# A change to a kernel

A Trainium2 kernel in Tile. Each change is traced through the code before it is run; then its result is given, and at the end why.

## The inputs

From the reference program:

~~~python
kernel_name = 'mk_adj_preln_d1_adj_768_5037e4'
def setup_inputs(seed: int = 0):
    np.random.seed(seed)
    _w = jnp.asarray
    def _rec_inputs():
        import jax
        import jax.numpy as jnp
        _gk = jax.random.key(seed)
        x = -0.001003 + 1 * jax.random.normal(jax.random.fold_in(_gk, 1), (64, 256, 768), jnp.float32)
        _a = jax.random.bernoulli(jax.random.fold_in(_gk, 2), 0.015625, (64, 256, 256))
        adj = _a.astype(jnp.int32)
        return x, adj
    x, adj = _rec_inputs()
    def _L0_gnn_setup():
        import jax, jax.numpy as jnp
        import numpy as np
        B, L, H = (8, 256, 768)
        R = 128
        NUM_REL = 80
        NUM_BASE = NUM_REL // 2
        key = jax.random.key(seed)
        ks = jax.random.split(key, 12)
        s = 0.02
        E = jax.random.normal(ks[3], (NUM_REL, R), jnp.float32) * s
        E = E.at[0].set(0.0)
        return {'hidden_states': jax.random.normal(ks[0], (B, L, H), jnp.float32), 'heads': jax.random.randint(ks[1], (B, L, L), 0, 2), 'rels': jax.random.randint(ks[2], (B, L, L), 0, NUM_BASE), 'E': E, 'Wadj': jax.random.normal(ks[4], (H, H), jnp.float32) * s, 'badj': jnp.zeros((H,), jnp.float32), 'Wrev': jax.random.normal(ks[5], (H, H), jnp.float32) * s, 'brev': jnp.zeros((H,), jnp.float32), 'Wself': jax.random.normal(ks[6], (H, H), jnp.float32) * s, 'bself': jnp.zeros((H,), jnp.float32), 'Wr': jax.random.normal(ks[7], (H, R), jnp.float32) * s, 'br': jnp.zeros((H,), jnp.float32), 'Wrr': jax.random.normal(ks[8], (H, R), jnp.float32) * s, 'brr': jnp.zeros((H,), jnp.float32)}
    _L0_gnn_all = _L0_gnn_setup()
    _L0_gnn_in = {k: v for k, v in _L0_gnn_all.items() if k in ('E', 'Wadj', 'badj', 'Wrev', 'brev', 'Wself', 'bself', 'Wr', 'br', 'Wrr', 'brr', )}
    del _L0_gnn_all
    return {
        "x": x,
        "adj": adj,
        "L0_gnn_E": _L0_gnn_in["E"],
        "L0_gnn_Wadj": _L0_gnn_in["Wadj"],
        "L0_gnn_badj": _L0_gnn_in["badj"],
        "L0_gnn_Wrev": _L0_gnn_in["Wrev"],
        "L0_gnn_brev": _L0_gnn_in["brev"],
        "L0_gnn_Wself": _L0_gnn_in["Wself"],
        "L0_gnn_bself": _L0_gnn_in["bself"],
        "L0_gnn_Wr": _L0_gnn_in["Wr"],
        "L0_gnn_br": _L0_gnn_in["br"],
        "L0_gnn_Wrr": _L0_gnn_in["Wrr"],
        "L0_gnn_brr": _L0_gnn_in["brr"],
    }
~~~

## The kernel

This version passes the check below. Parts that the changes do not touch are left out, as marked.

~~~python
from contextlib import ExitStack
import concourse.bass as bass
import concourse.tile as tile
from concourse import mybir
from concourse.bass import ts
from concourse.masks import make_identity
from concourse._compat import with_exitstack
F32 = mybir.dt.float32
F32R = mybir.dt.float32r
BF16 = mybir.dt.bfloat16
I32 = mybir.dt.int32
AF = mybir.ActivationFunctionType
ALU = mybir.AluOpType
AX = mybir.AxisListType
P = 128
EPS = 1e-5
NMEAN, RSTD, RDEG, RRDEG = 8, 9, 10, 11
STEP = 4096.0
LOWER = 1.0 - 2.0**-13
PRODUCTS = {
    5: ("b0+b1", "+10"),
    7: ("a1+a2", "+22"),
# ... lines 23 to 29 left out
    6: ("a0+a2+b2", "+01 -20"),
    4: ("b2", "+21 -11 -20"),
    14: ("a0+a1+b0+b1", "-02"),
    12: ("a0+a2+b0+b2", "-01"),
    13: ("a0", "-00 +20 +02"),
    1: ("b0", "-00 +10 +01"),
}
LEFT1 = {
    "b0+b1": ("b0", ALU.add, "b1", "t0"),
    "b2-a1": ("b2", ALU.subtract, "a1", "t1"),
    "a1+b1": ("a1", ALU.add, "b1", "t2"),
    "a1+b0+b1": ("a1+b1", ALU.add, "b0", "b0"),
    "a0+a1+b0+b1": ("a0", ALU.add, "a1+b0+b1", "b1"),
    "a2+b2": ("a2", ALU.add, "b2", "a2"),
}
LEFT2 = {
    "a0+a2": ("a0", ALU.add, "a2", "a0"),
    "a1+a2": ("a1", ALU.add, "a2", "a1"),
    "a0+a2+b2": ("a0+a2", ALU.add, "b2", "a2"),
    "b1+b2": ("b1", ALU.add, "b2", "b1"),
    "a0+a2+b0+b2": ("b0", ALU.add, "a0+a2+b2", "a0+a2"),
}
ROWS = ((0, 1, None), (1, 2, None), (0, None, 2), (0, 2, 0), (1, None, 1), (1, 1, 0))
PARTS1 = {
# ... lines 54 to 60 left out
    "14": (14, "y", 2, ((-1, 0, 2),)),
    "2": (2, "z", 0, ((1, 0, 1),)),
    "3": (3, "w", 1, ((1, 1, 2),)),
    "13": (13, "y", 3, ((-1, 0, 0),)),
}
PARTS2 = {
# ... lines 67 to 75 left out
    "12": (12, "x", 4, ((-1, 1, 1),)),
    "1": (1, "x", 5, ((-1, 1, 0),)),
}
FIRST = """
o0 o1 adj xt W10 W22 adj' x' W12 W02 statistics0 statistics1 degrees0 degrees1 tokens spread rows1 row1 normalise0 normalise1 second0 second1 left
W11 W00 W20 W21 W01 row0 u0 u1 u2 u3 u4 u5 w5 storeX b0+b1* a1+b1 a1+b0+b1 w8 degrees0' degrees1' adj''
statistics0' statistics1' tokens' self0 self1 relu xt' storeXs b2-a1 w3 w11 rows2 normalise0' normalise1'
o1' 5 8 spread' w13 w14 rows3 a0+a1+b0+b1 11 second0' 14 w10 3 second1' w2 x'' 13 10
a2+b2 left' self0' self1' degrees0'' degrees1'' u0' statistics0'' statistics1'' tokens''
2 u1' out1 o0' relu' u2' u3' adj''' xt'' spread'' u4' u5' storeX' storeXs' normalise0'' normalise1'' second0'' b2-a1' b0+b1' second1'' x'''
a1+b1' a1+b0+b1' out0
"""
SECOND = """
o1' 10a left' self0' self1' degrees0'' degrees1'' u0' 5a 10 statistics0'' statistics1'' tokens'' u1' 5 8
relu' u2' u3' a0+a1+b0+b1 11a 14 a2+b2 adj''' 11 u4' xt'' 2 spread'' u5' 3 normalise0'' normalise1''
out1 o0' 13 storeX' storeXs' second0'' b2-a1' b0+b1' second1'' x''' s10' s5' a1+b1' a1+b0+b1' out0
"""
STEP1 = """
left' degrees0'' u1' self0' 10a u2' 5a statistics0'' self1' u0' 5 statistics1'' 10 s11 degrees1'' adj''' o1' u3' relu' 8 11a u4' tokens'' u5' a0+a1+b0+b1 xt'' 11 normalise1'' b2-a1' spread'' storeX' storeXs' second1'' a2+b2 14 b0+b1' s10' 3 normalise0'' second0'' a1+b1' 2 13 x''' out0 a1+b0+b1' out1 o0' s5'
"""
LAST1 = """
10a sweep2 load^ 5a 10 5 o0^ load^^ V22 V20 V11 s11 V01 V21 flag a0+a2^ a1+a2^ a0+a2+b2^ b1+b2^ v7 v9 v15 a0+a1+b0+b1 8 V00 a2+b2 11a 14 11 V10 v6 2 v4 3 v1 out1 13 v12 out0
"""
FIRST2 = """
o1 o0' load'' tokT 9 a0+a2+b0+b2 a0+a2' a1+a2' a0+a2+b2' b1+b2' 15 7 6 s9' 4 s7' 12 out0 o1' s15' 9a' 1 out1
"""
SECOND2 = """
o0' load'' tokT a0+a2+b0+b2 a0+a2' a1+a2' a0+a2+b2' b1+b2' 7a 9 15 7 6 s9' 4 s7' 12 out0 o1' s15' 9a' 1 out1
"""
STEP2 = """
7a a0+a2+b0+b2 a1+a2' b1+b2' a0+a2' 9 s4 15a 7 6 load'' s9' 15 4a tokT 12 s7' o0' 4 out0 s15' 9a' a0+a2+b2' 1 out1 o1'
"""
PLACES1 = {
    5: (0, 12, 13), 10: (1, 8, 9), 8: (2,), 11: (3, 10, 11), 14: (4,), 3: (5,), 13: (6,), 2: (7,),
    "10": (0,), "02": (4,), "12": (3,), "00": (6,), "21": (7,), "22": (8,), "11": (9,), "20": (10,), "01": (11,),
}
PLACES2 = {
    7: (8, 3, 4), 9: (9, 10, 11), 15: (1, 7, 5), 6: (12,), 4: (13, 6, 14), 12: (0,), 1: (2,),
    "22": (8,), "20": (9,), "11": (1,), "21": (13,), "01": (0,), "00": (2,), "10": (3,),
}
IN_WORDS = {5: 2, 10: 3, 11: 4, 9: 1, 7: 1, 15: 2, 4: 2}
@with_exitstack
def kernel_body(
# ... lines 119 to 121 left out
    x_t: bass.AP,
    adj: bass.AP,
    e_t: bass.AP,
    wadj_t: bass.AP,
# ... lines 126 to 131 left out
):
    nc = tc.nc
    B, L, H = x.shape
    NREL = e_t.shape[1]
    NBASE = NREL // 2
    C = L // P
    F = H // P
    HO = H // 2
    NB = H // 3
    NROW = 5
    x_v = x.rearrange("b (c p) d -> b p c d", p=P)
    xt_v = x_t.rearrange("b (f p) i -> b p f i", p=P)
    adj_v = adj.rearrange("b (c p) s j -> b p c s j", p=P)
    out_v = out.rearrange("b (c p) d -> b p c d", p=P)
    const = ctx.enter_context(tc.tile_pool(name="const", bufs=1))
    ident = const.tile([P, P], F32, name="ident")
    make_identity(nc, ident)
    ones = const.tile([P, 1], F32, name="ones")
    nc.vector.memset(ones, 1.0)
    half = const.tile([P, C], F32, name="half")
    nc.vector.memset(half, -0.5)
    others = const.tile([P, B, C], F32, name="others")
    flag = const.tile([1, 1], I32, name="flag")
    def main_path(main: ExitStack):
        first_sweep, first_banks = ExitStack(), ExitStack()
        pool1 = main.enter_context(tc.tile_pool(name="pool1", bufs=1))
        pool2 = main.enter_context(tc.tile_pool(name="pool2", bufs=2))
        pool3 = main.enter_context(tc.tile_pool(name="pool3", bufs=3))
        dram = main.enter_context(tc.tile_pool(name="dram", bufs=3, space=bass.MemoryType.DRAM))
        kept = main.enter_context(tc.tile_pool(name="kept", bufs=1, space=bass.MemoryType.DRAM))
        ps = main.enter_context(tc.tile_pool(name="ps", bufs=1, space=bass.MemoryType.PSUM))
        first1 = first_sweep.enter_context(tc.tile_pool(name="first1", bufs=1))
        first2 = first_sweep.enter_context(tc.tile_pool(name="first2", bufs=2))
        ps1 = first_banks.enter_context(tc.tile_pool(name="ps1", bufs=1, space=bass.MemoryType.PSUM))
        ps2 = first_banks.enter_context(tc.tile_pool(name="ps2", bufs=2, space=bass.MemoryType.PSUM))
        second = {}
        rows = pool1.tile([P, len(ROWS), NB], F32R, name="rows")
        hilo = first1.tile([P, 2, C, H], F32R, name="hilo")
        xT = first1.tile([P, F, L], F32, name="xT")
        tok = [pool1.tile([P, C, NROW], F32, name=f"tok{i}") for i in range(2)]
        cols = [pool1.tile([P, C, 64], F32, name=f"cols{i}") for i in range(2)]
        W, words = {}, {}
        def place(i, dtype, name):
            pool = second["pool"] if i == 14 else pool1
            return pool.tile([P, F, NB], dtype, tag=f"w{i}", name=name)
        def load_block(places, name):
            W[name] = place(places[name][0], F32, f"w{name}")
            v = (wadj_t, wrev_t, wself_t)[int(name[0])].rearrange("(f p) o -> p f o", p=P)
            nc.sync.dma_start(W[name], v[:, :, ts(int(name[1]), NB)])
# ... lines 181 to 208 left out
        def split_right(places, n):
            first, diff = (place(i, F32R, f"w{n}_{i}") for i in places[n][1:])
            nc.scalar.activation(first, W[n], AF.Copy, scale=LOWER)
            nc.vector.tensor_tensor(diff, W[n], first.bitcast(F32), op=ALU.subtract)
            others = place(places[n][0], F32R, f"w{n}_others")
            nc.scalar.activation(others, diff.bitcast(F32), AF.Copy, scale=STEP)
            nc.vector.scalar_tensor_tensor(
                diff, first.bitcast(F32), -1.0 / STEP, diff.bitcast(F32), op0=ALU.mult, op1=ALU.add
            )
            words[n] = first, others, diff
        def top_copy(b, name, of):
            top = ps.tile([P, H], F32, tag="top", name=f"top_{name}_{b}")
            nc.scalar.activation(top.rearrange("p (f i) -> p f i", i=of.shape[-1]), of, AF.Copy)
            return top
        made = [0]
        def split_left(b, n):
            value = S[b]["L"][PRODUCTS[n][0]]
            sets = 3 if "banks1" in second else 2
            tags = [("l00", "l01", "l02"), ("l10", "l11", "l12"), ("t0", "t1", "t2")][made[0] % sets]
            made[0] += 1
            first, others, diff = (
                pool1.tile([P, F, P], F32R, tag=tag, name=f"{tag}_{n}_{b}") for tag in tags
            )
            nc.scalar.activation(first, value, AF.Copy, scale=LOWER)
            top = top_copy(b, n, first.bitcast(F32)).rearrange("p (f i) -> p f i", f=F)
            nc.vector.tensor_tensor(others, value, top, op=ALU.subtract)
            nc.vector.scalar_tensor_tensor(diff, others.bitcast(F32), -STEP, top, op0=ALU.mult, op1=ALU.add)
            words[b, n] = first, others, diff
        R = {}
        def load_rows():
            sizes = {"full": len(ROWS) * NB, "brow": H, "pick": 2 * P, "eT": NREL}
            work = pool2.tile([P, sum(sizes.values())], F32, tag="X", name="rows_work")
            wr = pool2.tile([P, 2, H], F32, tag="Xs", name="rows_wr")
            at = 0
            for n, size in sizes.items():
                R[n] = work[:, at : at + size]
                at += size
            for k in range(2):
                R[f"wr{k}"] = wr[:, k, :]
            nc.gpsimd.memset(work[:, : at - NREL], 0.0)
            R["full"] = R["full"].rearrange("p (k n) -> p k n", n=NB)
            R["pick"] = R["pick"].rearrange("p (k n) -> p k n", n=P)
            brow = R["brow"]
            nc.sync.dma_start(R["eT"], e_t)
            nc.sync.dma_start(R["wr0"], wr_t)
            nc.sync.dma_start(R["wr1"], wrr_t)
            for q in range(4):
                nc.sync.dma_start(brow[q * 32 : q * 32 + NROW, :], bias)
        def prepare_rows():
            eT, brow, pick = (R[n] for n in ("eT", "brow", "pick"))
            wr = R["wr0"], R["wr1"]
            for k, at in ((0, 1), (1, NBASE + 1)):
                to = pick[:, k, :].rearrange("p (q r) -> p q r", q=4)[:, :, 3 + k]
                nc.scalar.activation(to, eT[:, at : at + 1].to_broadcast([P, 4]), AF.Copy)
            for n in range(2):
                pr = ps2.tile([P, 512], F32, tag="pa", name=f"pr{n}")
                for k in range(2):
                    nc.tensor.matmul(pr[:, :HO], pick[:, k, :], wr[k][:, ts(n, HO)], start=(k == 0), stop=(k == 1))
                nc.vector.tensor_add(brow[:, ts(n, HO)], brow[:, ts(n, HO)], pr[:, :HO])
        def place_rows():
            brow, full = R["brow"], R["full"]
            hi = place(12, F32R, "rows_hi")
            for c in range(C):
                at = slice(c * 64, (c + 1) * 64)
                for k, (of, plus, minus) in enumerate(ROWS):
                    if of == c and minus is None:
                        nc.scalar.activation(full[at, k, :], brow[at, ts(plus, NB)], AF.Copy)
                    elif of == c and plus is None:
                        nc.scalar.activation(full[at, k, :], brow[at, ts(minus, NB)], AF.Copy, scale=-1.0)
                    elif of == c:
                        nc.gpsimd.tensor_tensor(
                            full[at, k, :], brow[at, ts(plus, NB)], brow[at, ts(minus, NB)], op=ALU.subtract
                        )
            nc.scalar.activation(hi, full, AF.Copy)
            nc.gpsimd.tensor_tensor(rows, full, hi.bitcast(F32), op=ALU.subtract)
            for q in (0, 2):
                at = slice(q * 32, (q + 1) * 32)
                nc.scalar.activation(rows[at], hi[at].bitcast(F32), AF.Copy)
        S = [{} for _ in range(B)]
        def load_x(b):
            s = S[b]
            s["x"] = first1.tile([P, C, H], F32, tag="x", name=f"x_{b}")
            nc.sync.dma_start(s["x"], x_v[b])
        def load_adj(b):
            s = S[b]
            s["adj"] = first1.tile([P, C, 2, L], I32, tag="adj", name=f"adj_{b}")
            nc.sync.dma_start(s["adj"], adj_v[b])
        def load_xt(b):
            nc.sync.dma_start(xT, xt_v[b])
        def load_sums(b, c, sweep):
            s = S[b]
            s["o", c] = pool3.tile([P, H], F32, tag="o", name=f"o{sweep}_{c}_{b}")
            nc.sync.dma_start(s["o", c], x_v[b][:, c, :] if sweep == 1 else s["sums"][:, c, :])
        def store_sums(b, c, sweep):
            s = S[b]
            if sweep == 1 and "sums" not in s:
                s["sums"] = kept.tile([P, C, H], F32, name=f"sums_{b}")
            to = s["sums"] if sweep == 1 else out_v[b]
            nc.sync.dma_start(to[:, c, :], s["o", c])
        def degrees(b, c):
            s = S[b]
            t = tok[b % 2]
            if c == 0:
                s["a"] = first2.tile([P, C, 2, L], F32R, tag="a", name=f"a_{b}")
                s["squares"] = first2.tile([P, C], F32, tag="squares", name=f"squares_{b}")
            for k in range(2):
                nc.scalar.activation(
                    s["a"][:, c, k, :], s["adj"][:, c, k, :], AF.Copy, accum_out=t[:, c, 4 - k : 5 - k]
                )
            junk = first1.tile([P, L], BF16, tag="junk", name=f"junk_{b}_{c}")
            nc.scalar.activation(junk, s["adj"][:, c, 1, :], AF.Square, accum_out=s["squares"][:, c : c + 1])
        def statistics(b, c):
            s = S[b]
            if c == 0:
                s["stats"] = first2.tile([P, C, 2, 6], F32, tag="stats", name=f"stats_{b}")
            for n in range(2):
                nc.vector.bn_stats(s["stats"][:, c, n, :], (s["o", c] if b == 0 else s["x"][:, c, :])[:, ts(n, HO)])
            nc.vector.bn_aggr(cols[b % 2][:, c, NMEAN : RSTD + 1], s["stats"][:, c, :, :])
        def token_values(b):
            s = S[b]
            t, v = tok[b % 2], cols[b % 2]
            nc.gpsimd.tensor_scalar(v[:, :, RSTD], v[:, :, RSTD], EPS, None, op0=ALU.add)
            nc.gpsimd.tensor_tensor(v[:, :, RSTD], v[:, :, RSTD], half, op=ALU.pow)
            nc.gpsimd.tensor_scalar(v[:, :, NMEAN], v[:, :, NMEAN], -1.0, None, op0=ALU.mult)
            nc.gpsimd.tensor_tensor(others[:, b, :], s["squares"], t[:, :, 3], op=ALU.subtract)
            nc.gpsimd.tensor_scalar(t[:, :, 0:2], t[:, :, 3:5], 0.0, None, op0=ALU.is_gt)
            nc.gpsimd.tensor_scalar(v[:, :, RDEG : RRDEG + 1], t[:, :, 3:5], 1.0, None, op0=ALU.max)
            nc.vector.reciprocal(v[:, :, RDEG : RRDEG + 1], v[:, :, RDEG : RRDEG + 1])
            to = v.rearrange("p c (k r) -> p c k r", k=2)[:, :, :, :NROW]
            nc.gpsimd.tensor_copy(to, t.unsqueeze(2).to_broadcast([P, C, 2, NROW]))
        def spread(b):
            s = S[b]
            v = cols[b % 2]
            pt = ps1.tile([P, P], F32, tag="pt", name=f"pt_{b}")
            nc.tensor.transpose(pt, v.rearrange("p c k -> p (c k)"), ident)
            line = pool2.tile([P, P], F32, tag="line", name=f"line_{b}")
            nc.scalar.activation(line, pt, AF.Copy)
            s["row"] = first1.tile([P, 4, L], F32, tag="row", name=f"row_{b}")
            if b > 0:
                d = dram.tile([4, C, P], F32, tag="d", name=f"d_{b}")
                for c in range(C):
                    nc.sync.dma_start(d[:, c, :], line[c * 64 + NMEAN : c * 64 + RRDEG + 1, :])
                nc.sync.dma_start(
                    s["row"].rearrange("p k i -> p (k i)"), d.rearrange("k c p -> (k c p)").partition_broadcast(P)
                )
            s["tokT"] = pool3.tile([P, P], F32R, tag="tokT", name=f"tokT_{b}")
            nc.scalar.activation(s["tokT"], line, AF.Copy)
            s["line"] = kept.tile([P, P], F32, name=f"kept_line_{b}")
            nc.sync.dma_start(s["line"], line)
        def row_first(k):
            pb = ps2.tile([P, 512], F32, tag="pa", name=f"pb{k}")
            for m in range(2):
                for c in range(C):
                    col = cols[0][:, c, NMEAN + 2 * k + m : NMEAN + 2 * k + m + 1]
                    nc.tensor.matmul(
                        pb[:, m * L + c * P : m * L + (c + 1) * P], col.to_broadcast([P, P]), ident, start=True, stop=True
                    )
            nc.scalar.activation(S[0]["row"][:, 2 * k : 2 * k + 2, :].rearrange("p k i -> p (k i)"), pb, AF.Copy)
        def normalise(b, c):
            s = S[b]
            v = cols[b % 2]
            if b == 0 and c == 0:
                s["x"] = place(13, F32, "x_0").rearrange("p f n -> p (f n)").rearrange("p (c h) -> p c h", c=C)
            hx = s["x"][:, c, :]
            if b == 0:
                nc.vector.tensor_scalar(hx, s["o", c], v[:, c, NMEAN : NMEAN + 1], 0.0, op0=ALU.add, op1=ALU.max)
            else:
                nc.scalar.activation(hx, hx, AF.Relu, bias=v[:, c, NMEAN : NMEAN + 1])
            nc.scalar.activation(hilo[:, 0, c, :], hx, AF.Copy, scale=v[:, c, RSTD : RSTD + 1])
        def second_half(b, c):
            rstd = cols[b % 2][:, c, RSTD : RSTD + 1]
            first = hilo[:, 0, c, :].bitcast(F32)
            top = first if b == 0 else top_copy(b, f"h{c}", first.unsqueeze(1))
            nc.vector.scalar_tensor_tensor(
                hilo[:, 1, c, :], S[b]["x"][:, c, :], rstd, top, op0=ALU.mult, op1=ALU.subtract
            )
        def new_left(b, sweep):
            s = S[b]
            pools = (second["pool"], second["pool"]) if sweep == 2 and b % 3 == 1 else (pool2, pool2)
            s["X"] = pools[0].tile([P, F, 2, L], F32, tag="X", name=f"X{sweep}_{b}")
            s["Xs"] = pools[1].tile([P, F, L], F32, tag="Xs", name=f"Xs{sweep}_{b}")
            s["L"] = {f"{'ab'[c]}{k}": s["X"][:, :, k, ts(c, P)] for c in range(C) for k in range(2)}
            s["L"] |= {f"{'ab'[c]}2": s["Xs"][:, :, ts(c, P)] for c in range(C)}
        def store_left(b, n):
            many = 2 if n == "X" else 1
            s = S[b]
            s["kept_" + n] = kept.tile([P, F, many, L], F32, name=f"kept_{n}_{b}")
            nc.scalar.dma_start(s["kept_" + n], s[n] if many > 1 else s[n].unsqueeze(2))
        def load_left(b):
            s = S[b]
            new_left(b, 2)
            nc.scalar.dma_start(s["X"], s["kept_X"])
            nc.scalar.dma_start(s["Xs"], s["kept_Xs"][:, :, 0, :])
            s["line2"] = pool2.tile([P, P], F32, tag="line", name=f"line2_{b}")
            nc.sync.dma_start(s["line2"], s["line"])
        def self_features(b, k):
            row = S[b]["row"]
            parts = ((0, F // 2), (F // 2, F)) if b == 0 else ((0, F),)
            for (f0, f1), eng in zip(parts, (nc.gpsimd, nc.vector)):
                v = xT[:, f0:f1, :]
                op = (ALU.add, ALU.mult)[k]
                eng.tensor_tensor(v, v, row[:, k : k + 1, :].to_broadcast([P, f1 - f0, L]), op=op)
        def relu_features(b):
            nc.scalar.activation(S[b]["Xs"], xT, AF.Relu)
        def aggregate(b, f):
            s = S[b]
            pa = ps2.tile([P, 512], F32, tag="pa", name=f"pa_{b}_{f}")
            k = 0
            for c in range(C):
                for part in range(2):
                    nc.tensor.matmul(
                        pa, hilo[:, part, c, ts(f, P)], s["a"][:, c, :, :].rearrange("p s i -> p (s i)"),
                        start=(k == 0), stop=(k == 2 * C - 1),
                    )
                    k += 1
            nc.vector.tensor_mul(
                s["X"][:, f, :, :].rearrange("p s i -> p (s i)"), pa, s["row"][:, 2:4, :].rearrange("p s i -> p (s i)")
            )
        def combine_left(b, name, eng=None):
            L = S[b]["L"]
            x, op, y, home = {**LEFT1, **LEFT2}[name]
            if home in L:
                L[name] = L[home]
            else:
                L[name] = pool1.tile([P, F, P], F32, tag=home, name=f"{name}_{b}")
            (eng or nc.gpsimd).tensor_tensor(L[name], L[x], L[y], op=op)
        def product_first(b, n, bank):
            l, r = words[b, n], words[n]
            for k in range(2):
                for f in range(F):
                    nc.tensor.matmul(
                        bank, l[k][:, f, :], r[k][:, f, :], start=(k == 0 and f == 0), stop=(k == 1 and f == F - 1)
                    )
            nc.scalar.activation(bank, bank, AF.Copy, scale=1.0 + 1.0 / STEP)
        def product(b, n, bank, start, row=None):
            if (b, n) in words:
                l, r, start = words[b, n][2], words[n][2], False
            else:
                l, r = S[b]["L"][PRODUCTS[n][0]], W[n]
            for f in range(F):
                nc.tensor.matmul(
                    bank, l[:, f, :], r[:, f, :], start=(start and f == 0), stop=(row is None and f == F - 1),
                    skip_group_check=not start,
                )
            if row is not None:
                nc.tensor.matmul(bank, S[b]["tokT"], rows[:, row, :], start=False, stop=True, skip_group_check=not start)
        def add_out(b, bank, sign, c, n, many=1):
            o = S[b]["o", c][:, n * NB : (n + many) * NB]
            if many > 1:
                o = o.rearrange("p (k n) -> p k n", k=many)
                bank = bank.unsqueeze(1).to_broadcast([P, many, NB])
            if sign > 0:
                nc.vector.tensor_add(o, o, bank)
            else:
                nc.vector.tensor_sub(o, o, bank)
        def multiply(b, n, name, row, reads, sweep):
            banks = S[b].setdefault(f"banks{sweep}", {})
            if reads is None and (b, n) not in words:
                return
            start = name not in banks
            if start:
                if name == "y" or name == "x" and b % 2:
                    pool, tag = ps, "y"
                elif name == "x":
                    pool, tag = second["banks1"], "x"
                else:
                    pool, tag = ps2 if sweep == 1 else second["banks3"], "q"
                banks[name] = pool.tile([P, 512], F32, tag=tag, name=f"{name}{sweep}_{b}")[:, :NB]
            if reads is None:
                product_first(b, n, banks[name])
                return
            product(b, n, banks[name], start, row)
            for read in reads:
                add_out(b, banks[name], *read)
        def flag_others():
            total = pool1.tile([P, 1], F32, name="total")
            nc.vector.tensor_reduce(total, others.rearrange("p b c -> p (b c)"), AX.X, ALU.add)
            pf = ps1.tile([P, P], F32, tag="pt", name="pf")
            nc.tensor.matmul(pf[:1, :1], total, ones[:, :1], start=True, stop=True)
            nc.vector.tensor_scalar(flag, pf[:1, :1], 1.0, None, op0=ALU.min)
        def change_sweep():
            first_sweep.close()
            second["pool"] = main.enter_context(tc.tile_pool(name="second", bufs=1))
        def tok_rows(b):
            s = S[b]
            s["tokT"] = pool3.tile([P, P], F32R, tag="tokT", name=f"tokT2_{b}")
            nc.scalar.activation(s["tokT"], s["line2"], AF.Copy)
        once = {
            "rows1": load_rows, "rows2": prepare_rows, "rows3": place_rows, "sweep2": change_sweep, "flag": flag_others,
        }
        of_sample = {
            "adj": load_adj, "x": load_x, "xt": load_xt, "tokens": token_values, "spread": spread,
            "left": lambda b: new_left(b, 1), "relu": relu_features,
            "storeX": lambda b: store_left(b, "X"), "storeXs": lambda b: store_left(b, "Xs"),
            "load": load_left, "tokT": tok_rows,
        }
        of_part = {
            "degrees": degrees, "statistics": statistics, "normalise": normalise, "second": second_half,
            "self": self_features, "u": aggregate, "row": lambda b, k: row_first(k),
        }
        def run(order, M, sweep, parts, places):
            for item in order.split():
                name = item.rstrip("'^")
# ... lines 512 to 552 left out
        second["banks1"] = main.enter_context(tc.tile_pool(name="second1", bufs=1, space=bass.MemoryType.PSUM))
        second["banks3"] = main.enter_context(tc.tile_pool(name="second3", bufs=4, space=bass.MemoryType.PSUM))
        for t in range(B):
            run(FIRST2 if t == 0 else SECOND2 if t == 1 else STEP2, t, 2, PARTS2, PLACES2)
    def general_path(sub: ExitStack):
        pool1 = sub.enter_context(tc.tile_pool(name="g1", bufs=1))
        psum = sub.enter_context(tc.tile_pool(name="gp", bufs=2, space=bass.MemoryType.PSUM))
        w_sb = [pool1.tile([P, F, H], F32, name=f"g_w{i}") for i in range(3)]
        for t, src in zip(w_sb, (wadj_t, wrev_t, wself_t)):
            nc.sync.dma_start(t, src.rearrange("(f p) o -> p f o", p=P))
        brow = pool1.tile([NROW, H], F32, name="g_brow")
        nc.sync.dma_start(brow, bias)
        eT = pool1.tile([P, NREL], F32, name="g_eT")
        nc.sync.dma_start(eT, e_t)
        wide = pool1.tile([P, P], F32, name="g_ones")
        nc.vector.memset(wide, 1.0)
        ew = pool1.tile([NREL, 2, H], F32, name="g_ew")
        for s, src in enumerate((wr_t, wrr_t)):
            w = pool1.tile([P, H], F32, name=f"g_wr{s}")
            nc.sync.dma_start(w, src)
            for n in range(2):
                pe = psum.tile([P, 512], F32, tag="po", name=f"g_pe{s}{n}")
                nc.tensor.matmul(pe[:NREL, :HO], eT, w[:, ts(n, HO)], start=True, stop=True)
                nc.vector.tensor_copy(ew[:, s, ts(n, HO)], pe[:NREL, :HO])
        with tc.For_i(0, B, 1) as b:
            x_sb = pool1.tile([P, C, H], F32, name="g_x")
            nc.sync.dma_start(x_sb, x_v[b])
            adj_sb = pool1.tile([P, C, 2, L], I32, name="g_adj")
            nc.sync.dma_start(adj_sb, adj_v[b])
            val = pool1.tile([P, C, 2, L], F32, name="g_val")
            nc.vector.tensor_copy(val, adj_sb)
            stats = pool1.tile([P, C, 2, 6], F32, name="g_stats")
            mv = pool1.tile([P, C, 2], F32, name="g_mv")
            h = pool1.tile([P, C, H], F32, name="g_h")
# ... lines 587 to 597 left out
            tok = pool1.tile([P, C, NROW], F32, name="g_tok")
# ... lines 599 to 605 left out
            tokT = pool1.tile([NROW, L], F32, name="g_tokT")
            for c in range(C):
                pt = psum.tile([P, 512], F32, tag="pt", name=f"g_pt{c}")
                nc.tensor.transpose(pt[:NROW, :P], tok[:, c, :], ident)
                nc.vector.tensor_copy(tokT[:, ts(c, P)], pt[:NROW, :P])
            pd = psum.tile([P, 512], F32, tag="pt", name="g_pd")
# ... lines 612 to 615 left out
            rdeg = pool1.tile([P, 2 * L], F32, name="g_rdeg")
# ... lines 617 to 619 left out
            left = pool1.tile([P, F, 3, L], F32, name="g_left")
            for f in range(F):
                pa = psum.tile([P, 512], F32, tag="pt", name=f"g_pa{f}")
# ... lines 623 to 628 left out
                ph = psum.tile([P, 512], F32, tag="po", name=f"g_ph{f}")
# ... lines 630 to 632 left out
            junk = pool1.tile([P, L], F32, name="g_junk")
            idx = pool1.tile([P, C, 2, L], F32, name="g_idx")
# ... lines 635 to 642 left out
            sums = pool1.tile([P, NREL], F32, name="g_sums")
            sumsT = pool1.tile([NREL, 2, L], F32, name="g_sumsT")
            for s in range(2):
                for c in range(C):
# ... lines 647 to 651 left out
                    ps = psum.tile([P, 512], F32, tag="pt", name=f"g_ps{s}{c}")
                    nc.tensor.transpose(ps[:NREL, :P], sums, ident)
                    nc.vector.tensor_copy(sumsT[:, s, ts(c, P)], ps[:NREL, :P])
            for c in range(C):
                for n in range(2):
# ... lines 657 to 659 left out
                    po = psum.tile([P, 512], F32, tag="po", name=f"g_po{c}{n}")
# ... lines 661 to 673 left out
_PRE = "L0_gnn_"
_TRANSPOSED = ("E", "Wadj", "Wrev", "Wself", "Wr", "Wrr")
_ROWS = ("badj", "brev", "bself", "br", "brr")
def kernel(**inputs):
# ... lines 678 to 682 left out
    x, adj = _np.asarray(inputs["x"]), _np.asarray(inputs["adj"])
# ... lines 684 to 692 left out
    for name, a in given.items():
        a = _np.ascontiguousarray(a)
        arrays[f"in_{name}_dram"] = a
        args.append(nc.dram_tensor(f"in_{name}_dram", a.shape, _mybir.dt.from_np(a.dtype), kind="ExternalInput").ap())
    args.append(nc.dram_tensor("out_0_dram", x.shape, _mybir.dt.float32, kind="ExternalOutput").ap())
# ... lines 698 to 702 left out
~~~

## The check

Each version is built for the chip and then run in the instruction-level simulator with its race detector on. The run must end, and the outputs must be finite and agree with the reference within bounds. A version can fail by a data race, a semaphore race, a deadlock, NaN or inf, wrong values, a read of memory that it has not written, or a refusal by the build. The simulator fills memory that was never written with NaN and refuses most reads of bytes that still belong to an earlier tile. Tile gives a tile its slot at its first write; tiles of one tag take their slots in the order in which the code first writes them, while other ready work may be reordered; a deadlock over slots is found when the kernel is built.

## Change 1, to the kernel above

~~~diff
--- before.py
+++ after.py
@@ -36,7 +36,7 @@
 }
 LEFT1 = {
     "b0+b1": ("b0", ALU.add, "b1", "t0"),
-    "b2-a1": ("b2", ALU.subtract, "a1", "t1"),
+    "b2-a1": ("b2", ALU.subtract, "a1", "t0"),
     "a1+b1": ("a1", ALU.add, "b1", "t2"),
     "a1+b0+b1": ("a1+b1", ALU.add, "b0", "b0"),
     "a0+a1+b0+b1": ("a0", ALU.add, "a1+b0+b1", "b1"),
@@ -49,6 +49,7 @@
     "b1+b2": ("b1", ALU.add, "b2", "b1"),
     "a0+a2+b0+b2": ("b0", ALU.add, "a0+a2+b2", "a0+a2"),
 }
+ROWS1 = 4
 ROWS = ((0, 1, None), (1, 2, None), (0, None, 2), (0, 2, 0), (1, None, 1), (1, 1, 0))
 PARTS1 = {
     "10a": (10, "z", None, None),
@@ -58,10 +59,11 @@
     "8": (8, "y", None, ((1, 1, 2),)),
     "11a": (11, "w", None, None),
     "11": (11, "w", None, ((-1, 0, 2),)),
-    "14": (14, "y", 2, ((-1, 0, 2),)),
+    "14": (14, "y", 2, ((-1, 0, 0, 2, 2),)),
     "2": (2, "z", 0, ((1, 0, 1),)),
     "3": (3, "w", 1, ((1, 1, 2),)),
-    "13": (13, "y", 3, ((-1, 0, 0),)),
+    "13a": (13, "s", None, None),
+    "13": (13, "s", 3, ((-1, 0, 0),)),
 }
 PARTS2 = {
     "7a": (7, "v", None, None),
@@ -73,28 +75,32 @@
     "6": (6, "x", None, ((1, 0, 1),)),
     "4a": (4, "t", None, None),
     "4": (4, "t", None, ((-1, 0, 1), (1, 1, 1))),
-    "12": (12, "x", 4, ((-1, 1, 1),)),
-    "1": (1, "x", 5, ((-1, 1, 0),)),
+    "12": (12, "x", 4, ((-1, 1, 0, 2),)),
+    "1a": (1, "s", None, None),
+    "1": (1, "s", 5, ((-1, 1, 0),)),
 }
 FIRST = """
-o0 o1 adj xt W10 W22 adj' x' W12 W02 statistics0 statistics1 degrees0 degrees1 tokens spread rows1 row1 normalise0 normalise1 second0 second1 left
-W11 W00 W20 W21 W01 row0 u0 u1 u2 u3 u4 u5 w5 storeX b0+b1* a1+b1 a1+b0+b1 w8 degrees0' degrees1' adj''
-statistics0' statistics1' tokens' self0 self1 relu xt' storeXs b2-a1 w3 w11 rows2 normalise0' normalise1'
-o1' 5 8 spread' w13 w14 rows3 a0+a1+b0+b1 11 second0' 14 w10 3 second1' w2 x'' 13 10
-a2+b2 left' self0' self1' degrees0'' degrees1'' u0' statistics0'' statistics1'' tokens''
-2 u1' out1 o0' relu' u2' u3' adj''' xt'' spread'' u4' u5' storeX' storeXs' normalise0'' normalise1'' second0'' b2-a1' b0+b1' second1'' x'''
-a1+b1' a1+b0+b1' out0
+o0 o1 adj xt W10 W22 x' W12 W02 statistics0 statistics1 degrees0 degrees1 adj' tokens spread rows1 row1
+normalise0 normalise1 second0 second1 left W11 W00 W20 W21 W01 row0 u0 u1 u2 u3 u4 u5 w5 storeX b0+b1* a1+b1
+a1+b0+b1 w8 degrees0' degrees1' adj'' statistics0' statistics1' tokens' self0 self1 relu xt' storeXs b2-a1
+w3 w11 rows2 normalise0' normalise1' o1' 5 8 spread' w13 w14 rows3 a0+a1+b0+b1 11 second0' 14 w10 3 second1'
+w2 x'' 13a 13 10 a2+b2 2 xt'' left' self0' self1' degrees0'' degrees1'' u0' statistics0'' statistics1''
+tokens'' u1' out1 o0' relu' u2' u3' adj''' spread'' u4' u5' storeX' storeXs' normalise0'' normalise1''
+second0'' b2-a1' b0+b1' second1'' x''' a1+b1' a1+b0+b1' out0
 """
 SECOND = """
 o1' 10a left' self0' self1' degrees0'' degrees1'' u0' 5a 10 statistics0'' statistics1'' tokens'' u1' 5 8
-relu' u2' u3' a0+a1+b0+b1 11a 14 a2+b2 adj''' 11 u4' xt'' 2 spread'' u5' 3 normalise0'' normalise1''
-out1 o0' 13 storeX' storeXs' second0'' b2-a1' b0+b1' second1'' x''' s10' s5' a1+b1' a1+b0+b1' out0
+relu' u2' u3' a0+a1+b0+b1 11a 14 adj''' 11 a2+b2 2 xt'' u4' spread'' u5' 3 normalise0'' normalise1'' out1
+o0' 13a 13 storeX' b0+b1' s5' storeXs' second0'' second1'' x''' a1+b1' a1+b0+b1' out0 b2-a1'
 """
 STEP1 = """
-left' degrees0'' u1' self0' 10a u2' 5a statistics0'' self1' u0' 5 statistics1'' 10 s11 degrees1'' adj''' o1' u3' relu' 8 11a u4' tokens'' u5' a0+a1+b0+b1 xt'' 11 normalise1'' b2-a1' spread'' storeX' storeXs' second1'' a2+b2 14 b0+b1' s10' 3 normalise0'' second0'' a1+b1' 2 13 x''' out0 a1+b0+b1' out1 o0' s5'
+left' degrees0'' u1' self0' 10a u2' 5a statistics0'' self1' u0' 5 statistics1'' 10 s11 degrees1'' adj''' o1'
+u3' relu' 8 11a u4' tokens'' u5' a0+a1+b0+b1 11 a2+b2 2 xt'' normalise1'' spread'' storeX' storeXs'
+second1'' 14 3 normalise0'' second0'' a1+b1' a1+b0+b1' s13 13a b0+b1' s5' b2-a1' s10' 13 x''' out0 out1 o0'
 """
 LAST1 = """
-10a sweep2 load^ 5a 10 5 o0^ load^^ V22 V20 V11 s11 V01 V21 flag a0+a2^ a1+a2^ a0+a2+b2^ b1+b2^ v7 v9 v15 a0+a1+b0+b1 8 V00 a2+b2 11a 14 11 V10 v6 2 v4 3 v1 out1 13 v12 out0
+10a sweep2 load^ 5a 10 5 o0^ load^^ V22 V20 V11 s11 V01 V21 flag a0+a2^ a1+a2^ a0+a2+b2^ b1+b2^ v7 v9 v15
+a0+a1+b0+b1 8 V00 11a 14 11 a2+b2 2 V10 v6 v4 3 v1 out1 s13 13a 13 v12 out0
 """
 FIRST2 = """
 o1 o0' load'' tokT 9 a0+a2+b0+b2 a0+a2' a1+a2' a0+a2+b2' b1+b2' 15 7 6 s9' 4 s7' 12 out0 o1' s15' 9a' 1 out1
@@ -103,17 +109,18 @@
 o0' load'' tokT a0+a2+b0+b2 a0+a2' a1+a2' a0+a2+b2' b1+b2' 7a 9 15 7 6 s9' 4 s7' 12 out0 o1' s15' 9a' 1 out1
 """
 STEP2 = """
-7a a0+a2+b0+b2 a1+a2' b1+b2' a0+a2' 9 s4 15a 7 6 load'' s9' 15 4a tokT 12 s7' o0' 4 out0 s15' 9a' a0+a2+b2' 1 out1 o1'
+7a a0+a2+b0+b2 a1+a2' b1+b2' a0+a2' 9 s4 15a 7 6 load'' s1 15 4a tokT 12 s9' 1a 4 out0 s7' a0+a2+b2' 1 o0'
+s15' 9a' out1 o1'
 """
 PLACES1 = {
-    5: (0, 12, 13), 10: (1, 8, 9), 8: (2,), 11: (3, 10, 11), 14: (4,), 3: (5,), 13: (6,), 2: (7,),
+    5: (0, 12, 13), 10: (1, 8, 9), 8: (2,), 11: (3, 10, 11), 14: (4,), 3: (5,), 13: (6, 15, 16), 2: (7,),
     "10": (0,), "02": (4,), "12": (3,), "00": (6,), "21": (7,), "22": (8,), "11": (9,), "20": (10,), "01": (11,),
 }
 PLACES2 = {
-    7: (8, 3, 4), 9: (9, 10, 11), 15: (1, 7, 5), 6: (12,), 4: (13, 6, 14), 12: (0,), 1: (2,),
+    7: (8, 3, 4), 9: (9, 10, 11), 15: (1, 7, 5), 6: (12,), 4: (13, 6, 14), 12: (0,), 1: (2, 15, 16),
     "22": (8,), "20": (9,), "11": (1,), "21": (13,), "01": (0,), "00": (2,), "10": (3,),
 }
-IN_WORDS = {5: 2, 10: 3, 11: 4, 9: 1, 7: 1, 15: 2, 4: 2}
+IN_WORDS = {5: 2, 10: 3, 11: 4, 13: 5, 9: 1, 7: 1, 15: 2, 4: 2, 1: 2}
 @with_exitstack
 def kernel_body(
     ctx: ExitStack,
@@ -165,9 +172,9 @@
         ps1 = first_banks.enter_context(tc.tile_pool(name="ps1", bufs=1, space=bass.MemoryType.PSUM))
         ps2 = first_banks.enter_context(tc.tile_pool(name="ps2", bufs=2, space=bass.MemoryType.PSUM))
         second = {}
-        rows = pool1.tile([P, len(ROWS), NB], F32R, name="rows")
+        rows1 = first1.tile([P, ROWS1, NB], F32R, name="rows1")
+        rows2 = kept.tile([P, len(ROWS) - ROWS1, NB], F32, name="kept_rows2")
         hilo = first1.tile([P, 2, C, H], F32R, name="hilo")
-        xT = first1.tile([P, F, L], F32, name="xT")
         tok = [pool1.tile([P, C, NROW], F32, name=f"tok{i}") for i in range(2)]
         cols = [pool1.tile([P, C, 64], F32, name=f"cols{i}") for i in range(2)]
         W, words = {}, {}
@@ -227,7 +234,8 @@
             tags = [("l00", "l01", "l02"), ("l10", "l11", "l12"), ("t0", "t1", "t2")][made[0] % sets]
             made[0] += 1
             first, others, diff = (
-                pool1.tile([P, F, P], F32R, tag=tag, name=f"{tag}_{n}_{b}") for tag in tags
+                (second["pool"] if tag == "t1" else pool1).tile([P, F, P], F32R, tag=tag, name=f"{tag}_{n}_{b}")
+                for tag in tags
             )
             nc.scalar.activation(first, value, AF.Copy, scale=LOWER)
             top = top_copy(b, n, first.bitcast(F32)).rearrange("p (f i) -> p f i", f=F)
@@ -236,9 +244,10 @@
             words[b, n] = first, others, diff
         R = {}
         def load_rows():
-            sizes = {"full": len(ROWS) * NB, "brow": H, "pick": 2 * P, "eT": NREL}
-            work = pool2.tile([P, sum(sizes.values())], F32, tag="X", name="rows_work")
-            wr = pool2.tile([P, 2, H], F32, tag="Xs", name="rows_wr")
+            sizes = {"brow": H, "pick": 2 * P, "eT": NREL}
+            work = place(12, F32, "rows_work").rearrange("p f n -> p (f n)")
+            wr = place(15, F32, "rows_wr").rearrange("p f n -> p (f n)").rearrange("p (k n) -> p k n", n=H)
+            R["full"] = place(16, F32, "rows_full")
             at = 0
             for n, size in sizes.items():
                 R[n] = work[:, at : at + size]
@@ -246,7 +255,7 @@
             for k in range(2):
                 R[f"wr{k}"] = wr[:, k, :]
             nc.gpsimd.memset(work[:, : at - NREL], 0.0)
-            R["full"] = R["full"].rearrange("p (k n) -> p k n", n=NB)
+            nc.gpsimd.memset(R["full"], 0.0)
             R["pick"] = R["pick"].rearrange("p (k n) -> p k n", n=P)
             brow = R["brow"]
             nc.sync.dma_start(R["eT"], e_t)
@@ -267,7 +276,7 @@
                 nc.vector.tensor_add(brow[:, ts(n, HO)], brow[:, ts(n, HO)], pr[:, :HO])
         def place_rows():
             brow, full = R["brow"], R["full"]
-            hi = place(12, F32R, "rows_hi")
+            hi, rows = (place(i, F32R, f"rows_{i}") for i in (13, 15))
             for c in range(C):
                 at = slice(c * 64, (c + 1) * 64)
                 for k, (of, plus, minus) in enumerate(ROWS):
@@ -284,6 +293,8 @@
             for q in (0, 2):
                 at = slice(q * 32, (q + 1) * 32)
                 nc.scalar.activation(rows[at], hi[at].bitcast(F32), AF.Copy)
+            nc.scalar.activation(rows1, rows[:, :ROWS1, :].bitcast(F32), AF.Copy)
+            nc.sync.dma_start(rows2, rows[:, ROWS1:, :].bitcast(F32))
         S = [{} for _ in range(B)]
         def load_x(b):
             s = S[b]
@@ -294,7 +305,9 @@
             s["adj"] = first1.tile([P, C, 2, L], I32, tag="adj", name=f"adj_{b}")
             nc.sync.dma_start(s["adj"], adj_v[b])
         def load_xt(b):
-            nc.sync.dma_start(xT, xt_v[b])
+            s = S[b]
+            s["Xs"] = pool2.tile([P, F, L], F32, tag="Xs", name=f"Xs1_{b}")
+            nc.sync.dma_start(s["Xs"], xt_v[b])
         def load_sums(b, c, sweep):
             s = S[b]
             s["o", c] = pool3.tile([P, H], F32, tag="o", name=f"o{sweep}_{c}_{b}")
@@ -315,8 +328,8 @@
                 nc.scalar.activation(
                     s["a"][:, c, k, :], s["adj"][:, c, k, :], AF.Copy, accum_out=t[:, c, 4 - k : 5 - k]
                 )
-            junk = first1.tile([P, L], BF16, tag="junk", name=f"junk_{b}_{c}")
-            nc.scalar.activation(junk, s["adj"][:, c, 1, :], AF.Square, accum_out=s["squares"][:, c : c + 1])
+            entries = s["adj"][:, c, 1, :]
+            nc.scalar.activation(entries.bitcast(F32), entries, AF.Square, accum_out=s["squares"][:, c : c + 1])
         def statistics(b, c):
             s = S[b]
             if c == 0:
@@ -339,9 +352,9 @@
         def spread(b):
             s = S[b]
             v = cols[b % 2]
-            pt = ps1.tile([P, P], F32, tag="pt", name=f"pt_{b}")
+            pt = ps1.tile([P, 512], F32, tag="pt", name=f"pt_{b}")[:, :P]
             nc.tensor.transpose(pt, v.rearrange("p c k -> p (c k)"), ident)
-            line = pool2.tile([P, P], F32, tag="line", name=f"line_{b}")
+            line = pool1.tile([P, P], F32, tag="line", name=f"line_{b}")
             nc.scalar.activation(line, pt, AF.Copy)
             s["row"] = first1.tile([P, 4, L], F32, tag="row", name=f"row_{b}")
             if b > 0:
@@ -351,7 +364,7 @@
                 nc.sync.dma_start(
                     s["row"].rearrange("p k i -> p (k i)"), d.rearrange("k c p -> (k c p)").partition_broadcast(P)
                 )
-            s["tokT"] = pool3.tile([P, P], F32R, tag="tokT", name=f"tokT_{b}")
+            s["tokT"] = pool2.tile([P, P], F32R, tag="tokT", name=f"tokT_{b}")
             nc.scalar.activation(s["tokT"], line, AF.Copy)
             s["line"] = kept.tile([P, P], F32, name=f"kept_line_{b}")
             nc.sync.dma_start(s["line"], line)
@@ -386,7 +399,8 @@
             s = S[b]
             pools = (second["pool"], second["pool"]) if sweep == 2 and b % 3 == 1 else (pool2, pool2)
             s["X"] = pools[0].tile([P, F, 2, L], F32, tag="X", name=f"X{sweep}_{b}")
-            s["Xs"] = pools[1].tile([P, F, L], F32, tag="Xs", name=f"Xs{sweep}_{b}")
+            if sweep == 2:
+                s["Xs"] = pools[1].tile([P, F, L], F32, tag="Xs", name=f"Xs2_{b}")
             s["L"] = {f"{'ab'[c]}{k}": s["X"][:, :, k, ts(c, P)] for c in range(C) for k in range(2)}
             s["L"] |= {f"{'ab'[c]}2": s["Xs"][:, :, ts(c, P)] for c in range(C)}
         def store_left(b, n):
@@ -399,17 +413,17 @@
             new_left(b, 2)
             nc.scalar.dma_start(s["X"], s["kept_X"])
             nc.scalar.dma_start(s["Xs"], s["kept_Xs"][:, :, 0, :])
-            s["line2"] = pool2.tile([P, P], F32, tag="line", name=f"line2_{b}")
+            s["line2"] = second["pool"].tile([P, P], F32, tag=f"line{b % 2}", name=f"line2_{b}")
             nc.sync.dma_start(s["line2"], s["line"])
         def self_features(b, k):
             row = S[b]["row"]
             parts = ((0, F // 2), (F // 2, F)) if b == 0 else ((0, F),)
             for (f0, f1), eng in zip(parts, (nc.gpsimd, nc.vector)):
-                v = xT[:, f0:f1, :]
+                v = S[b]["Xs"][:, f0:f1, :]
                 op = (ALU.add, ALU.mult)[k]
                 eng.tensor_tensor(v, v, row[:, k : k + 1, :].to_broadcast([P, f1 - f0, L]), op=op)
         def relu_features(b):
-            nc.scalar.activation(S[b]["Xs"], xT, AF.Relu)
+            nc.scalar.activation(S[b]["Xs"], S[b]["Xs"], AF.Relu)
         def aggregate(b, f):
             s = S[b]
             pa = ps2.tile([P, 512], F32, tag="pa", name=f"pa_{b}_{f}")
@@ -451,12 +465,15 @@
                     skip_group_check=not start,
                 )
             if row is not None:
-                nc.tensor.matmul(bank, S[b]["tokT"], rows[:, row, :], start=False, stop=True, skip_group_check=not start)
-        def add_out(b, bank, sign, c, n, many=1):
-            o = S[b]["o", c][:, n * NB : (n + many) * NB]
+                right = rows1[:, row, :] if row < ROWS1 else second["rows"][:, row - ROWS1, :]
+                nc.tensor.matmul(bank, S[b]["tokT"], right, start=False, stop=True, skip_group_check=not start)
+        def add_out(b, bank, sign, c, n, many=1, step=1):
+            o = S[b]["o", c]
             if many > 1:
-                o = o.rearrange("p (k n) -> p k n", k=many)
+                o = o.rearrange("p (k n) -> p k n", n=NB)[:, n : n + (many - 1) * step + 1 : step, :]
                 bank = bank.unsqueeze(1).to_broadcast([P, many, NB])
+            else:
+                o = o[:, ts(n, NB)]
             if sign > 0:
                 nc.vector.tensor_add(o, o, bank)
             else:
@@ -471,6 +488,8 @@
                     pool, tag = ps, "y"
                 elif name == "x":
                     pool, tag = second["banks1"], "x"
+                elif name == "s" and sweep == 1:
+                    pool, tag = ps1, "pt"
                 else:
                     pool, tag = ps2 if sweep == 1 else second["banks3"], "q"
                 banks[name] = pool.tile([P, 512], F32, tag=tag, name=f"{name}{sweep}_{b}")[:, :NB]
@@ -483,15 +502,19 @@
         def flag_others():
             total = pool1.tile([P, 1], F32, name="total")
             nc.vector.tensor_reduce(total, others.rearrange("p b c -> p (b c)"), AX.X, ALU.add)
-            pf = ps1.tile([P, P], F32, tag="pt", name="pf")
+            pf = ps1.tile([P, 512], F32, tag="pt", name="pf")
             nc.tensor.matmul(pf[:1, :1], total, ones[:, :1], start=True, stop=True)
             nc.vector.tensor_scalar(flag, pf[:1, :1], 1.0, None, op0=ALU.min)
         def change_sweep():
             first_sweep.close()
             second["pool"] = main.enter_context(tc.tile_pool(name="second", bufs=1))
+            work = second["pool"].tile([P, len(ROWS) - ROWS1, NB], F32, name="rows2_work")
+            nc.sync.dma_start(work, rows2)
+            second["rows"] = second["pool"].tile([P, len(ROWS) - ROWS1, NB], F32R, name="rows2")
+            nc.scalar.activation(second["rows"], work, AF.Copy)
         def tok_rows(b):
             s = S[b]
-            s["tokT"] = pool3.tile([P, P], F32R, tag="tokT", name=f"tokT2_{b}")
+            s["tokT"] = pool2.tile([P, P], F32R, tag="tokT", name=f"tokT2_{b}")
             nc.scalar.activation(s["tokT"], s["line2"], AF.Copy)
         once = {
             "rows1": load_rows, "rows2": prepare_rows, "rows3": place_rows, "sweep2": change_sweep, "flag": flag_others,
~~~

### Trace

1. The diff in order.
   - `LEFT1`: `b2-a1` moves from tag `t1` to `t0`.
   - `ROWS1 = 4` splits the row constants.
   - `PARTS1`: 14 writes two column blocks, and 13 moves to bank `s` with a `13a`. `PARTS2`: 12 and 1 change the same way.
   - The order strings move `xt''`, `2`, `13a`, `s13`, `1a` and `s1`.
   - `PLACES1`, `PLACES2` and `IN_WORDS`: 13 and 1 gain slots `w15` and `w16`.
   - `rows` becomes `rows1` in pool `first1`, plus DRAM tile `rows2`. `xT` goes.
   - `split_left`: tag `t1` goes to `second["pool"]`.
   - `load_rows` and `place_rows` use slots 12, 13, 15 and 16.
   - `load_xt` writes `Xs` directly, and `relu_features` works in place.
   - `degrees` drops `junk` and squares onto `adj`.
   - `spread`: `pt` becomes a bank wide, `line` goes to `pool1`, `tokT` to `pool2`.
   - `line2` goes to the second pool. `product` picks its row from two tiles. `add_out` gains `step`. `multiply` maps `s` to `ps1` tag `pt`. `change_sweep` loads the last two rows.

2. Does the arithmetic of the outputs stay? Before, bank `y` held 5+8+14 when read into (0,2), then 5+8+14+13 when subtracted from (0,0). Now 14 reads `(-1, 0, 0, 2, 2)`: the slice `n : n + (many - 1) * step + 1 : step` is 0:3:2, blocks 0 and 2. Bank `s` then subtracts 13 alone from block 0. The sum is unchanged. In sweep 2, `(-1, 1, 0, 2)` gives 0:2:1, blocks 0 and 1, and 1 is subtracted alone from block 0. This is also the same.

3. Bank `s`: is it started properly? Without words, `start = name not in banks` is true at 13, so f=0 starts the group. With words, `product_first` starts it and `product` accumulates. Tag `pt` has one buffer. No `spread` or `flag` stands between `13a` and `13` in any of the four strings, so `pt` users are in sequence.

4. SBUF space in sweep 1, in bytes per partition.
   - `pool1`: 16 w slots 98304, six `l` tags 18432, `t0` and `t2` 6144, `cols` 1024, `line` 512, `tok` 128 padded, `total` 32: 124576.
   - `pool2`: X 24576, Xs 12288, tokT 1024: 37888. `pool3`: 9216.
   - `first1`: rows1 4096, hilo 12288, x 6144, adj 4096, row 4096: 30720.
   - `first2`: a 8192, stats 192, squares 64: 8448. `const`: 1120.
   - Total 211968 against about 212,800 (about 208 KiB). It fits by about 850.

   In sweep 2, `second` holds X 12288, Xs 6144, w14 6144, t1 3072, lines 1024 and two row tiles of 2048: 32768, below the 39168 freed.

5. The start-up tiles. `rows_work` needs 768+256+80 = 1104 floats, and slot 12 has 1536. `wr` needs 1536 and `full` needs 6*256; both fit exactly. `hi` in slot 13 follows `x_0`, whose last reader `second1` precedes `rows3`. `rows` in slot 15 follows `wr`, last read in `rows2`. Is slot 12 reused too early by product 5's words? Those are for b=2 on (`IN_WORDS` 5: 2), and `w5` calls a left-out path; `rows3` precedes that sample. The memset writes `pick` and `brow` before use, `full` has its own memset, and `eT` is loaded by DMA.

6. `t0` now serves two values. In `FIRST`, `b2-a1` is written in code before product 5 reads `b0+b1`, so its first write waits for 5. Product 5 needs no result of `b2-a1`. In `STEP1` the order is `b0+b1' s5' b2-a1' s10'`, so the slot is free after `s5'`. No cycle shows.

7. `split_left` sets. Two sets alternate: s5 l0, s10 l1, s11 l0, s13 l1, s5' l0, s10' l1. `s10'` stands before `13`, which still reads `l12`. The new `diff` must wait for 13, and 13 depends only on its own words, its weights and its bank. The wait ends without needing `s10'`. Tag `t1` is reached only when `"banks1" in second`, after the second pool exists.

8. `Xs`. `xt''` takes the buffer of sample b. In `STEP1` it comes after `a2+b2 2`; 14 and 13 read homes `b1` and `a0` in X. The value that 3 reads is left out. `left` comes after `xt` everywhere, so `s["Xs"]` exists. The in-place ReLU reads and writes the same elements.

9. `degrees`: both `Copy` passes for c read `adj` before `Square` overwrites `adj[:, c, 1, :]` as 4-byte floats. The other c is untouched, and the int32 entries are not read again.

10. Who owns `rows1` when it is read? It is created by `first1.tile([P, ROWS1, NB], F32R, name="rows1")`, and `first1` was entered on `first_sweep`. `change_sweep` runs `first_sweep.close()` and then opens `second`. When? `LAST1` begins `10a sweep2 load^`, before most of the last sample's products. Later in the same string stand `14`, `2`, `3` and `13`, with rows 2, 0, 1 and 3. All satisfy `row < ROWS1`, so `product` issues `matmul(bank, S[b]["tokT"], rows1[:, row, :], ...)` on a tile whose pool is already closed. Earlier the tile sat in `pool1`, which lives through both sweeps. The other `first1` and `first2` tiles (`hilo`, `x`, `adj`, `row`, `a`, `stats`, `squares`) have no reader in `LAST1`.

11. What lies on those bytes? `rows1` is the first tile of `first1`, 4096 B. The new pool opens where that space was freed. Its first tiles are `work` (2048 B) and `second["rows"]` (2048 B), both filled inside `change_sweep`; X and Xs for sample 1 follow with `load^^`. If the new pool starts at the same base, `work` covers rows 0 and 1, and `second["rows"]` covers rows 2 and 3. In any layout, 32768 of the 39168 freed bytes are taken again.

12. Can a dependency save it? The new tiles' writes can wait for readers of `rows1` traced before the close, but the four last reads are traced afterwards. Whether a release also counts accessors after the close is builder behaviour that the Trainium skill does not state. Nothing printed copies `rows1` elsewhere, and `change_sweep` reloads only rows 4 and 5.

13. The remaining places: `second["rows"]` is written before sweep 2 reads it, for 12 (index 0) and 1 (index 1). The DRAM write of `rows2` is tracked as a tile. `line{b % 2}` has one slot per parity, so the load of `line2` for b+2 waits until `tok_rows(b)` has read it.

14. Weighing: sums, space, banks and slot rotation close. The one break is `rows1`, read by the last sample's four row products after its pool has closed and its bytes have been handed to `second`. It occurs on every schedule. The likely first report is a read of bytes that belong to another tile; wrong finite values or a refusal by the builder are less likely forms.

Verdict before the run: it reads memory that it has not written, or goes out of bounds (chance of passing: 10 in 100).

### Result

The version deadlocked.

~~~text
DeadlockException: Deadlock detected!
Tile tokT_7_1565 (needed by I-1566, InstActivation from kernel.py::368) is waiting for a slot of tag 'tokT' of pool 'pool2' (bufs=2); all of that tag's slots are held by tokT_5_1080, tokT_6_1319.
Tile x_8_1650 (needed by I-1651, InstDMACopy from kernel.py::302) is waiting for a slot of tag 'x' of pool 'first1' (bufs=1); all of that tag's slots are held by x_7_1390.
If the tiles on a line above must be live at the same time, raise bufs= for their tag or give some of them another tag.
  line 721, in kernel: with _tile.TileContext(nc) as tc:
~~~

## Trying a fix

The message says that tokT_7, needed by activation I-1566, waits for a slot of tag `tokT` in `pool2` (bufs=2), both held by tokT_5 and tokT_6. Change 1 moved the tag there from `pool3`. `STEP1` runs `spread''` for sample 7 before `14`, `3` and `13` of sample 5 read tokT_5. From sample 5 on (`IN_WORDS` 13: 5), `13` first needs ScalarE work: `s13` and the scaling in `13a`. That work, like `normalise0''`, stands behind the waiting activation; likely ScalarE cannot pass it. So `13` never frees tokT_5, and x_7 keeps the slot that x_8 wants. Three slots are needed; moving `spread''` behind `13` would delay the row. `tok_rows` goes to the same pool. Step 10's `rows1`, read after `first_sweep.close()`, also needs a pool that stays open, `pool1`.

~~~diff
--- before.py
+++ after.py
@@ -173,5 +173,5 @@
         ps2 = first_banks.enter_context(tc.tile_pool(name="ps2", bufs=2, space=bass.MemoryType.PSUM))
         second = {}
-        rows1 = first1.tile([P, ROWS1, NB], F32R, name="rows1")
+        rows1 = pool1.tile([P, ROWS1, NB], F32R, name="rows1")
         rows2 = kept.tile([P, len(ROWS) - ROWS1, NB], F32, name="kept_rows2")
         hilo = first1.tile([P, 2, C, H], F32R, name="hilo")
@@ -365,5 +365,5 @@
                     s["row"].rearrange("p k i -> p (k i)"), d.rearrange("k c p -> (k c p)").partition_broadcast(P)
                 )
-            s["tokT"] = pool2.tile([P, P], F32R, tag="tokT", name=f"tokT_{b}")
+            s["tokT"] = pool3.tile([P, P], F32R, tag="tokT", name=f"tokT_{b}")
             nc.scalar.activation(s["tokT"], line, AF.Copy)
             s["line"] = kept.tile([P, P], F32, name=f"kept_line_{b}")
@@ -515,5 +515,5 @@
         def tok_rows(b):
             s = S[b]
-            s["tokT"] = pool2.tile([P, P], F32R, tag="tokT", name=f"tokT2_{b}")
+            s["tokT"] = pool3.tile([P, P], F32R, tag="tokT", name=f"tokT2_{b}")
             nc.scalar.activation(s["tokT"], s["line2"], AF.Copy)
         once = {
~~~

tokT_7 now takes the slot of tokT_4, whose readers ended a step earlier, so ScalarE goes on to `s13`. The third slot adds 512 bytes: 212480 of about 212,800 in sweep 1. Moving `rows1` keeps that total and leaves 35072 freed bytes for the 32768 of `second`. The main risks are a left-out allocation that uses the small spare space, and another slot wait at the change of sweep. Chance of passing: 75 in 100.

The patched version gave wrong values.

~~~text
output 0 (64, 256, 768): relative error 3.366e-01 (under 2e-2 is asked for); farthest at (59, 203, 14): -3.6051900386810303 for -1.050905466079712
~~~

### A second try, on top of the first

The deadlock is gone, and the run ends; the first fault hid a second one. Output 0 has relative error 3.366e-01 against the 2e-2 asked for, farthest at (59, 203, 14). `LEFT1` gives `a1+b0+b1` the home `b0`, so `combine_left` overwrites the rows of `b0`. Change 1 reordered `STEP1` to `a1+b1' a1+b0+b1' s13 13a b0+b1' s5'`. From sample 3 on, `b0+b1'` therefore adds `b1` to a1+b0+b1 and yields a1+b0+2·b1, which `s5'` splits for product 5. Before the change `b0+b1'` came first, as it still does in `FIRST` and `SECOND`. Tile keeps these conflicting accesses in the order of the code, so no race is reported. The repair puts `a1+b0+b1'` behind `b0+b1'`; the later split and product order stays. In the printed `LEFT2` orders no such early overwrite shows.

~~~diff
--- before.py
+++ after.py
@@ -97,5 +97,5 @@
 left' degrees0'' u1' self0' 10a u2' 5a statistics0'' self1' u0' 5 statistics1'' 10 s11 degrees1'' adj''' o1'
 u3' relu' 8 11a u4' tokens'' u5' a0+a1+b0+b1 11 a2+b2 2 xt'' normalise1'' spread'' storeX' storeXs'
-second1'' 14 3 normalise0'' second0'' a1+b1' a1+b0+b1' s13 13a b0+b1' s5' b2-a1' s10' 13 x''' out0 out1 o0'
+second1'' 14 3 normalise0'' second0'' a1+b1' s13 13a b0+b1' a1+b0+b1' s5' b2-a1' s10' 13 x''' out0 out1 o0'
 """
 LAST1 = """
~~~

`b0+b1'` reads the untouched `b0`, and `a1+b0+b1'` still finds `a1+b1` in `t2` and ends before product 8 of the next step. `storeX'` stands before both, so the kept X stays clean. The patch adds no tile and no byte, and `t0` is still free after the previous `s10'`. What remains is a wrong value that this one masks, perhaps in a left-out line or in sweep 2; the traced sums there agree. Chance of passing: 90 in 100.

The patched version passed the check.

The run confirms that both faults are gone: the deadlock and the early overwrite of `b0`. The patched version was not run on a chip. The patch cures both. It gives back `tokT`'s third slot, 512 bytes, and keeps the 4096 bytes of `rows1` through sweep 2, which the change had confined to sweep 1. No run tested the `rows1` hunk alone, so its need is not proven. That ScalarE cannot pass the waiting activation remains likely. The body of `run` is left out, so which sample a primed item means, and from which sample `s13` and `13a` do work, is read from the names in the order strings and from `IN_WORDS`.

## Why change 1 failed

Two rules decide the case. By the message, tiles of a tag that must live together may not outnumber its slots; `pool3` gave `tokT` three, and product 13 had no split of its left factor, so its read did not depend on later ScalarE copies.

By `combine_left`, a sum whose home is an operand destroys that operand, so every other reader of it has to stand earlier in the order string. Tile keeps conflicting accesses to one tile in the order of the code, so a wrong order gives a wrong sum without a race. The old `STEP1` had `b0+b1'` first.

On a chip. The build stops while the instructions are being ordered, so no program exists and nothing reaches a chip.

The trace in hindsight. Step 1 listed "`tokT` to `pool2`", and step 4 counted it only as 1024 bytes. No step followed its lifetime, although slots were followed by hand for `t0`, the `l` tags and `Xs`. Step 7 said that 13 "depends only on its own words, its weights and its bank"; that omits `tokT`, and the place of `s13` behind `spread''`.

The second fault was in reach too. Step 2 checked how products are added to the output and concluded "The sum is unchanged", but not whether each left factor still had its value. Step 6 quoted `b0+b1' s5' b2-a1' s10'` and looked at slots alone; one item earlier than `s13 13a` stands `a1+b0+b1'`, whose home is `b0`.

Steps 10 to 12 named `rows1` in the closed pool. The patched version keeps it in `pool1`, so the runs neither confirm nor clear that suspicion. Step 14's "sums, space, banks and slot rotation close" was false for the sums and for the rotation of `tokT`, which leaves "The one break" unsupported. Its "every schedule" outran step 12, which left the builder's handling open. Tile lets the first write of a tile wait for the last use of the tiles written earlier on its bytes. If `work` or `second["rows"]` lay on the bytes of `rows1`, its first write would therefore wait for the late row products; the likelier danger is then a wait that never ends, not the read of another tile's bytes that step 14 expected. No run tested this.

To carry over. When a change lowers a tag's slots in a software-pipelined order, count the samples alive between first write and last reader in the order strings. Do it again at the iteration where a late reader gains preparatory work on the engine that makes the waiting write. When it reorders in-place sums, check that every other reader of an operand's old value stands before the item that overwrites it.
